# A change to a kernel

A Trainium2 kernel in raw Bass. Each change is traced through the code before it is run; then its result is given, and at the end why.

## The inputs

From the reference program:

~~~python
kernel_name = 'mk_xattn_ffn_d2_seqx_r4_d12f69'
~~~

The reference program's inputs, by name, type and shape:

~~~text
x: float32 [8, 256, 512]
ctx_2048: float32 [8, 256, 512]
L0_xattn_time_decay: float32 [512]
L0_xattn_time_first: float32 [512]
L0_ffn_sw1: float32 [256, 512]
L0_ffn_swg: float32 [256, 512]
L0_ffn_sw2: float32 [512, 256]
L0_ffn_rw1: float32 [16, 256, 128]
L0_ffn_rwg: float32 [16, 256, 128]
L0_ffn_rw2: float32 [16, 128, 256]
L0_ffn_Wg: float32 [16, 512]
L0_ffn_Wdown: float32 [128, 512]
L0_ffn_Wup: float32 [512, 128]
L0_ffn_biases: float32 [16]
L1_xattn_Wh: float32 [4, 128, 128]
L1_xattn_wg_w: float32 [512, 512]
L1_xattn_wo_w: float32 [512, 512]
L1_xattn_gn_gamma: float32 [512]
L1_xattn_gn_beta: float32 [512]
L1_ffn_Wsh_up: float32 [2, 512, 256]
L1_ffn_Wsh_down: float32 [2, 256, 512]
L1_ffn_Wrt_up: float32 [16, 512, 256]
L1_ffn_Wrt_down: float32 [16, 256, 512]
L1_ffn_W_router: float32 [512, 16]
~~~

## The kernel

This version passes the check below. Parts that the changes do not touch are left out, as marked.

~~~python
from contextlib import ExitStack
import concourse.bass as bass
from concourse import mybir
F32 = mybir.dt.float32
F32R = mybir.dt.float32r
BF16 = mybir.dt.bfloat16
I32 = mybir.dt.int32
U32 = mybir.dt.uint32
ALU = mybir.AluOpType
ACT = mybir.ActivationFunctionType
AX_X = mybir.AxisListType.X
P = 128
B, S, D = 8, 256, 512
T = B * S
NT = T // P
GT = 4
GW = GT * P
NG = NT // GT
KD = D // P
LAT, HID, E0 = 128, 256, 16
TOP0 = 8
SCALE0 = 2.5
HJ = HID // P
E1 = 16
SLOTS = 2 * NT + E1 - 1
# ... lines 26 to 28 left out
    def __init__(self, sem, base=0):
        self.sem, self.base, self.n = sem, base, 0
# ... lines 31 to 34 left out
def product(pe, out, w, x, first=True, last=True):
    pe.matmul(out, w[0], x[0], start=first, stop=False)
    pe.matmul(out, w[0], x[1], start=False, stop=False)
    return pe.matmul(out, w[1], x[0], start=False, stop=last)
def whole(ap):
    return ap.bitcast(F32)
class Memory:
    def __init__(self, nc, ctx):
        self.nc, self.ctx, self.sems = nc, ctx, []
    def sb(self, name, shape, dtype=F32):
        return self.ctx.enter_context(self.nc.sbuf_tensor(name, shape, dtype))
    def pair(self, name, shape):
        return self.sb(name + "_hi", shape, F32R), self.sb(name + "_lo", shape, F32R)
    def bank(self, name, dtype=F32):
        return self.ctx.enter_context(self.nc.psum_tensor(name, [P, 512], dtype))
    def sem(self, name):
        self.sems.append(self.ctx.enter_context(self.nc.semaphore(name)))
        return self.sems[-1]
def wait_count(eng, sem, count):
    if not isinstance(count, int) or count > 0:
        eng.wait_ge(sem, count)
# ... lines 56 to 64 left out
def mix_stage(nc, kept, io):
    C_DOWN, C_SGATE, C_SUP, C_ROUTE = 0, LAT, LAT + HID, LAT + 2 * HID
    C_ALL = C_ROUTE + P
    SHIFT, U_LOW = 13.0, 64.0
    LOGIT, LOGIT_T, LATENT, HIDDEN, ROWS = 0, 1, 2, 3, 7
# ... lines 70 to 72 left out
    HALVES = 2
    with ExitStack() as ctx:
        mem = Memory(nc, ctx)
        sb, sem = mem.sb, mem.sem
        front = mem.pair("w_front", [P, KD, C_ALL])
        raw = sb("w_raw", [P, 2, C_ROUTE + E0])
# ... lines 79 to 123 left out
        x_loaded, ctx_loaded = sem("x_loaded"), sem("ctx_loaded")
        small_loaded, w_loaded = sem("small_loaded"), [sem("w_loaded_even"), sem("w_loaded_odd")]
        w_hi_ready, w_lo_ready = sem("w_hi_ready"), sem("w_lo_ready")
        set_dve, set_pool, set_act = sem("set_by_dve"), sem("set_by_pool"), sem("set_by_act")
        stats_ready, meanvar_ready, rstd_ready, vareps_ready, offset_ready, normed, turned = (
            [sem(f"{name}_{which}") for which in range(2)]
# ... lines 130 to 134 left out
        hi_ready, lo_ready = sem("xnt_hi_ready"), sem("xnt_lo_ready")
        filled, read_act, read_dve = sem("filled"), sem("read_by_act"), sem("read_by_dve")
# ... lines 137 to 142 stand in the diff
            return g * len(ACT_READS) + ACT_READS.index(fill) + 1
        def dve_read(g, fill):
            return g * len(DVE_READS) + DVE_READS.index(fill) + 1
        weight_parts = [(front[0][:, k, 0:C_ROUTE + E0], front[1][:, k, 0:C_ROUTE + E0], C_ROUTE + E0) for k in range(KD)]
        weight_parts += [(shared_down[0][:, j, :], shared_down[1][:, j, :], D) for j in range(HJ)]
        def load_weights(eng, n):
            src = io["w_front"][n * P:(n + 1) * P, :] if n < KD else io["sw2_t"][(n - KD) * P:(n - KD + 1) * P, :]
            eng.dma_start(raw[:, n % 2, 0:weight_parts[n][2]], src).then_inc(w_loaded[n % 2], 16)
        def by_chunk(ap):
            return ap.rearrange("p (c t) -> p c t", c=KD)
        def flat(ap):
# ... lines 154 to 159 left out
        def _(sp):
            x_in = io["x"].rearrange("(n p) d -> p n d", p=P)
            ctx_in = io["ctx_t"].rearrange("(c p) t -> p c t", p=P)
            def load_ctx(g):
                sp.dma_start(ctx_t[:, :, :], ctx_in[:, :, g * GW:(g + 1) * GW]).then_inc(ctx_loaded, 16)
            for g in range(NG):
                sp.dma_start(kept.x[:, g * GT:(g + 1) * GT, :], x_in[:, g * GT:(g + 1) * GT, :]
                             ).then_inc(x_loaded, 16)
                if g == 0:
                    sp.wait_ge(x_loaded, 16)
                    load_ctx(0)
                    sp.wait_ge(ctx_loaded, 16)
                sp.wait_ge(x_loaded, 16 * g + 16)
            for g in range(1, NG):
# ... lines 174 to 179 stand in the diff
        @block.gpsimd
        def _(pool):
# ... lines 182 to 189 left out
            def rstds(g, norm):
                pool.wait_ge(meanvar_ready[norm], g * GT + GT)
                pool.tensor_scalar(vareps[:, norm], meanvar[:, norm, :, 1], LN_EPS, None, ALU.add
                                   ).then_inc(vareps_ready[norm], 1)
                pool.tensor_scalar(minus_mean[:, norm], meanvar[:, norm, :, 0], -1.0, None, ALU.mult
                                   ).then_inc(vareps_ready[norm], 1)
                pool.wait_ge(vareps_ready[norm], 2 * g + 2)
                wait_count(pool, normed[norm], g * GT)
                pool.tensor_tensor(rstd[:, norm], vareps[:, norm], minus_half[:, :], ALU.pow).then_inc(rstd_ready[norm], 1)
                pool.wait_ge(rstd_ready[norm], g + 1)
                pool.tensor_tensor(offset[:, norm], minus_mean[:, norm], rstd[:, norm], ALU.mult).then_inc(offset_ready[norm], 1)
            def split_weights():
                for n, (hi, lo, width) in enumerate(weight_parts):
                    pool.wait_ge(w_hi_ready, n + 1)
                    pool.tensor_tensor(lo, raw[:, n % 2, 0:width], whole(hi), ALU.subtract).then_inc(w_lo_ready, 1)
# ... lines 205 to 211 left out
        def _(act):
# ... lines 213 to 246 left out
            def second_norm(g):
                wait_count(act, filled, (g - 1) * FILLS + ROWS)
                for i in range(GT):
                    act.wait_ge(turned[1], g * GT + i + 1)
                    act.activation(xnt[0][:, :, i * P:(i + 1) * P], by_chunk(norm_bank[i][:, :]),
                                   ACT.Copy).then_inc(hi_ready, 1)
            def logit(g):
                act.wait_ge(filled, g * FILLS + LOGIT + 1)
                act.activation(logit_t[:, :], out_bank[0][0:E0, :], ACT.Copy).then_inc(read_act, 1)
            def turned_logit_and_latent(g):
                act.wait_ge(filled, g * FILLS + LOGIT_T + 1)
                act.activation(minus_exp[:, g * GT * E0:(g + 1) * GT * E0], out_bank[1][:, 0:GT * E0],
                               ACT.Exp, scale=-1.0).then_inc(read_act, 1)
                act.wait_ge(filled, g * FILLS + LATENT + 1)
                act.activation(kept.latent[:, g * GW:(g + 1) * GW], out_bank[2][:, :], ACT.Copy).then_inc(read_act, 1)
            def squares(g, j):
                act.wait_ge(filled, g * FILLS + HIDDEN + 2 * j + 1)
                act.activation(relu2[:, j], out_bank[(HIDDEN + 2 * j) % 4][:, :], ACT.Relu).then_inc(read_act, 1)
                act.wait_ge(read_act, act_read(g, HIDDEN + 2 * j))
                act.activation(relu2[:, j], relu2[:, j], ACT.Square).then_inc(relu2_ready, 1)
            def turned_gates():
# ... lines 268 to 273 stand in the diff
                    load_weights(act, n)
                act.wait_ge(w_loaded[n % 2], 16 * (n // 2) + 16)
                hi, _, width = weight_parts[n]
                act.activation(hi, raw[:, n % 2, 0:width], ACT.Copy).then_inc(w_hi_ready, 1)
# ... lines 278 to 294 left out
                    keys(g + 1)
                normed_rows(g, 1)
# ... lines 297 to 302 stand in the diff
        @block.vector
        def _(dve):
            dve.memset(num_state[:, 0:1], 0.0)
            dve.memset(den_state[:, 0:1], 0.0)
            dve.memset(front[0][:, :, C_ROUTE + E0:C_ALL].bitcast(F32), 0.0)
            dve.memset(front[1][:, :, C_ROUTE + E0:C_ALL].bitcast(F32), 0.0).then_inc(set_dve, 1)
# ... lines 309 to 344 left out
            def denominators(g):
                first = steps.tick(dve.tensor_tensor(first_den[:, :, :], first_tokens(den[:, :, :]),
# ... lines 347 to 353 left out
            def numerators(g):
                first = steps.tick(dve.tensor_tensor(first_num[:, :, :], first_tokens(num[:, :, :]),
                                                     per_row(past_one[:, :]), ALU.mult))
                dve.wait_ge(wkv, first)
                for c in range(KD):
                    last = steps.tick(dve.scalar_tensor_tensor(num[:, c], num_state[:, c * GW:(c + 1) * GW], past[:, c:c + 1],
# ... lines 360 to 409 left out
            def hidden(g, j):
# ... lines 411 to 417 left out
                dve.wait_ge(hidden_ready, g * HJ + j + 1)
# ... lines 419 to 425 left out
            for g in range(NG):
# ... lines 427 to 442 left out
                for c in range(KD):
                    add(g, c)
# ... lines 445 to 453 stand in the diff
        @block.tensor
        def _(pe):
            pe.wait_ge(set_pool, 4)
            pe.wait_ge(set_dve, 1)
            def turn(g, which):
                for i in range(GT):
# ... lines 460 to 462 left out
                    elif which == 0:
                        wait_count(pe, key_ready, (g - 1) * GT + i + 3)
                        wait_count(pe, lo_ready, (g - 2) * GT + i + 1)
# ... lines 466 to 474 left out
            def turn_y(g, c):
                pe.wait_ge(y_ready, g * HALVES + c // 2 + 1)
                wait_count(pe, y_added, g * KD + c - 1)
                wait_count(pe, lo_ready, g * GT)
# ... lines 479 to 557 left out
            rows(NG - 1)
    return mem.sems
# ... lines 560 to 565 stand in the diff
    C_ALL = 2 * HID + HJ * LAT
    SPLIT_LAG, DOWN_LAG = 2, 4
# ... lines 568 to 576 stand in the diff
        relu2 = sb("expert_relu2", [P, 2, GW])
        prod = sb("expert_prod", [P, 2, GW])
        hid = sb("expert_hid", [P, 4, GW])
        hidp = mem.pair("expert_hidp", [P, 4, GW])
# ... lines 581 to 641 stand in the diff
                act.activation(hidp[0][:, m % 4], hid[:, m % 4], ACT.Copy).then_inc(hid_hi, 1)
            def pair_of_experts(e, last=False):
                for m in range(2 * HALVES):
                    n = e * HALVES + m
                    act.wait_ge(gate_filled, n + 1)
                    wait_count(act, relu2_ready, n - 1)
                    act.activation(relu[:, m % 2], gate_bank[m % 2][:, :], ACT.Relu).then_inc(relu_done, 1)
                    if m >= SPLIT_LAG or not starts(e):
                        hi(n - SPLIT_LAG, m - SPLIT_LAG)
                    act.wait_ge(relu_done, n + 1)
                    wait_count(act, prod_ready, n - 1)
                    act.activation(relu2[:, m % 2], relu[:, m % 2], ACT.Square).then_inc(relu2_ready, 1)
                    if m % HALVES == DOWN_LAG and not (last and m > HALVES):
# ... lines 655 to 660 stand in the diff
                pair_of_experts(e)
# ... lines 662 to 677 stand in the diff
            def lo(n, m):
                dve.wait_ge(hid_hi, n + 1)
                dve.tensor_tensor(hidp[1][:, m % 4], hid[:, m % 4], whole(hidp[0][:, m % 4]),
                                  ALU.subtract).then_inc(hid_lo, 1)
            def pair_of_experts(e, last=False):
                for m in range(2 * HALVES):
                    n = e * HALVES + m
                    dve.wait_ge(relu2_ready, n + 1)
                    dve.wait_ge(up_filled, n + 1)
                    wait_count(dve, hid_ready, n - 1)
                    dve.tensor_tensor(prod[:, m % 2], up_bank[m % 2][:, :], relu2[:, m % 2],
                                      ALU.mult).then_inc(prod_ready, 1)
                    if m >= SPLIT_LAG or not starts(e):
                        lo(n - SPLIT_LAG, m - SPLIT_LAG)
# ... lines 692 to 701 stand in the diff
                pair_of_experts(e)
# ... lines 703 to 708 stand in the diff
            for g in range(NG):
                done = pe.matmul(acc[g][:, :], zeros[:, 0:P], zeros[:, :], start=True, stop=True)
            done.then_inc(acc_opened, 1)
# ... lines 712 to 719 stand in the diff
                product(pe, up_bank[m % 2][:, :], [w[:, C_UP + j * P:C_UP + (j + 1) * P] for w in wp[i]],
                        x).then_inc(up_filled, 1)
            def down(n, m):
                m = m % (2 * HALVES)
                i, g, j = m // HALVES, m % HALVES // HJ, m % HJ
                w = [t[:, C_DOWN + j * LAT:C_DOWN + (j + 1) * LAT] for t in wp[i]]
# ... lines 726 to 729 left out
                done.then_inc(down_done, 1)
            def pair_of_experts(e):
                for m in range(2 * HALVES):
                    n = e * HALVES + m
                    if m % HALVES == 0:
                        pe.wait_ge(w_lo, e + m // HALVES + 1)
                    up(n, m)
                    if m >= DOWN_LAG or not starts(e):
                        down(n - DOWN_LAG, m - DOWN_LAG)
# ... lines 739 to 742 left out
            for m in range(2 * HALVES - DOWN_LAG, 2 * HALVES):
                down((E0 - 2) * HALVES + m, m)
    return mem.sems
class Split:
    def __init__(self, mem, name, parts, raw=None, loaded=None):
        self.parts = parts
        self.raw = raw if raw is not None else mem.sb(name + "_raw", [P, len(parts), max(p[3] for p in parts)])
        self.first_loaded, self.rest_loaded = loaded or (mem.sem(name + "_first_loaded"), mem.sem(name + "_rest_loaded"))
# ... lines 751 to 761 stand in the diff
            if n == 0:
                act.wait_ge(self.first_loaded, 16)
            if n == 1:
                act.wait_ge(self.rest_loaded, 16 * (len(self.parts) - 1))
            act.activation(self.parts[n][1], self.raw_part(n), ACT.Copy).then_inc(self.hi_ready, 1)
    def on_pool(self, pool, parts):
        for n in parts:
            _, hi, lo, _ = self.parts[n]
            pool.wait_ge(self.hi_ready, n + 1)
            pool.tensor_tensor(lo, self.raw_part(n), whole(hi), ALU.subtract).then_inc(self.lo_ready, 1)
    def on_vector(self, dve, parts):
        for n in parts:
            _, hi, lo, _ = self.parts[n]
            dve.wait_ge(self.hi_ready, n + 1)
            dve.tensor_tensor(lo, self.raw_part(n), whole(hi), ALU.subtract).then_inc(self.lo_ready, 1)
class Norm:
# ... lines 778 to 790 left out
    def on_pool(self, pool, n):
        wait_alone(pool, self.meanvar_ready, n * GT + GT, self.passed)
        pool.tensor_scalar(self.vareps[:, :], self.meanvar[:, :, 1], self.eps, None, ALU.add).then_inc(self.vareps_ready, 1)
        pool.wait_ge(self.vareps_ready, n + 1)
        wait_count(pool, self.normed, n * GT)
        pool.tensor_tensor(self.rstd[:, :], self.vareps[:, :], self.minus_half[:, :], ALU.pow).then_inc(self.rstd_ready, 1)
# ... lines 797 to 808 left out
class RouterNorm:
# ... lines 810 to 830 left out
        part = slice(g * GT, (g + 1) * GT)
# ... lines 832 to 841 left out
    def row_on_vector(self, dve, x, n, out):
        dve.tensor_scalar(out, x[:, n, :], self.meanvar[:, n, 0:1], self.rstd[:, n:n + 1],
                          ALU.subtract, ALU.mult).then_inc(self.normed[n // GT], 1)
def query_stage(nc, kept, io):
    FILLS = 2 * KD
# ... lines 847 to 865 stand in the diff
        block = ctx.enter_context(nc.Block())
        def by_chunk(ap):
            return ap.rearrange("p (c t) -> p c t", c=KD)
# ... lines 869 to 892 stand in the diff
                    act.activation(xnt[0][:, g % 2, :, i * P:(i + 1) * P], by_chunk(turn_bank[i % 2][:, :]),
                                   ACT.Copy).then_inc(hi_ready, 1)
            def outputs(g, fills):
                part = bass.ds(g * GW, GW)
                for m in fills:
# ... lines 898 to 921 stand in the diff
                    dve.tensor_tensor(row, row, row_bank[i % 2][:, :], ALU.add).then_inc(row_added, 1)
                    if i > 0:
                        wait_alone(dve, row_added, g * GT + i, kept.passed)
                        norm.stats_on_vector(dve, g, i - 1, kept.x[:, g * GT + i - 1, :])
                wait_alone(dve, row_added, g * GT + GT, kept.passed)
                norm.stats_on_vector(dve, g, GT - 1, kept.x[:, g * GT + GT - 1, :])
                norm.meanvar_on_vector(dve, g)
                for i in range(GT):
                    wait_count(dve, turned, (g - 1) * GT + i + 1)
                    norm.rows_on_vector(dve, i, kept.x[:, g * GT + i, :], xn[:, i, :])
                for i in range(GT):
                    part = slice(i * P, (i + 1) * P)
                    dve.wait_ge(hi_ready, g * GT + i + 1)
                    dve.tensor_tensor(xnt[1][:, g % 2, :, part], by_chunk(turn_bank[i % 2][:, :]),
                                      whole(xnt[0][:, g % 2, :, part]), ALU.subtract).then_inc(lo_ready, 1)
            rows(0)
            with dve.Fori(1, NG) as g:
# ... lines 939 to 950 stand in the diff
                    pe.wait_ge(norm.normed, g * GT + i + 1)
                    wait_count(pe, lo_ready, g * GT + i - 1)
# ... lines 953 to 956 left out
            def outputs(g, fills):
                pe.wait_ge(lo_ready, g * GT + GT)
                pe.wait_ge(split.lo_ready, len(split.parts))
                for m in fills:
# ... lines 961 to 964 left out
                    else:
                        for k in range(KD):
                            col = (m - KD) * P
                            done = product(pe, out_bank[m % 4][:, :], [w[:, k, col:col + P] for w in w_gate],
                                           [x[:, g % 2, k, :] for x in xnt], first=(k == 0), last=(k == KD - 1))
                    done.then_inc(filled, 1)
            def both(g):
                sums(g)
                outputs(g - 1, range(0, 6))
                turns(g)
# ... lines 975 to 982 stand in the diff
    H2 = S // 2
    MASKED = S + H2
# ... lines 985 to 995 stand in the diff
        valuep = mem.pair("valuep", [P, 2, B, P])
        scores = sb("scores", [P, MASKED])
        att = sb("att", [P, MASKED])
        attp = mem.pair("attp", [P, 2, S])
        key_bank = [mem.bank(f"key{i}") for i in range(2)]
# ... lines 1001 to 1007 stand in the diff
        value_turned, value_hi, value_lo = sem("value_turned"), sem("value_hi"), sem("value_lo")
# ... lines 1009 to 1012 left out
        def part(g):
# ... lines 1014 to 1020 stand in the diff
        @block.gpsimd
# ... lines 1022 to 1030 stand in the diff
                    pool.tensor_copy(w_head[n][:, :], whole(w_all[n][:, bass.ds(h * P, P)])).then_inc(w_slot, 1)
            place_weights(0)
            with pool.Fori(1, KD) as h:
# ... lines 1034 to 1041 stand in the diff
                else:
                    act.wait_ge(ctx_loaded, h * 16)
                wait_count(act, key_filled, h * NG)
                for g in range(NG):
                    act.activation(ctxp[0][:, part(g)], ctx_raw[:, part(g)], ACT.Copy).then_inc(ctx_hi, 1)
            def read_keys(h):
                for g in range(NG):
# ... lines 1049 to 1052 left out
                    act.activation(keys[:, part(g)], key_bank[g % 2][:, :], ACT.Copy).then_inc(keys_read, 1)
            def queries(h):
                wait_count(act, scored, h * 2)
                for g in range(NG):
                    act.activation(queryp[0][:, part(g)], kept.queries[:, h, part(g)], ACT.Copy).then_inc(query_hi, 1)
            def values(h):
                for g in range(NG):
# ... lines 1060 to 1062 left out
                    act.activation(valuep[0][:, :, 2 * g:2 * g + 2, :].rearrange("p t b d -> p b t d"),
                                   value_bank[g % 2][:, :].rearrange("p (b t d) -> p b t d", b=2, t=2),
                                   ACT.Copy).then_inc(value_hi, 1)
# ... lines 1066 to 1087 left out
        def _(dve):
# ... lines 1089 to 1147 left out
        def _(pe):
# ... lines 1149 to 1156 left out
            def head(h, more):
                for g in range(NG):
                    pe.wait_ge(keys_read, h * NG + g + 1)
                    wait_count(pe, value_lo, h * NG + g - 1)
                    for i in range(GT):
                        col = g * GW + i * P
# ... lines 1163 to 1197 left out
def output_stage(nc, kept, io):
    GN_EPS = 1e-3
    with ExitStack() as ctx:
        mem = Memory(nc, ctx)
        sb, sem = mem.sb, mem.sem
        w_out = mem.pair("w_out", [P, KD, D])
        split = Split(mem, "out_w", [(io["wo"][k * P:(k + 1) * P, :], w_out[0][:, k], w_out[1][:, k], D) for k in range(KD)],
                      raw=kept.router_norm.rows[1])
        norm = Norm(mem, "out_norm", GN_EPS, kept.passed)
# ... lines 1207 to 1213 left out
        row_bank = [mem.bank(f"row4{i}") for i in range(4)]
        small_loaded = sem("gamma_loaded")
        turned, y_read, z_ready, z_hi, z_lo = sem("turned4"), sem("y_read"), sem("z_ready"), sem("z_hi"), sem("z_lo")
        row_filled, row_added = sem("row4_filled"), sem("row4_added")
# ... lines 1218 to 1221 left out
        def _(pool):
# ... lines 1223 to 1237 left out
        def _(sp):
# ... lines 1239 to 1245 left out
        def _(act):
# ... lines 1247 to 1274 left out
        def _(dve):
# ... lines 1276 to 1329 left out
        def _(pe):
            def turns(g):
                for c in range(KD):
                    wait_count(pe, y_read, (g - 1) * KD + c + 1)
                    for i in range(GT):
                        if c == 0:
                            pe.wait_ge(norm.normed, g * GT + i + 1)
                        done = pe.transpose(turn_bank[c][:, i * P:(i + 1) * P], yn[:, i, c * P:(c + 1) * P], kept.ident[:, :])
                    done.then_inc(turned, 1)
            def rows(g):
                pe.wait_ge(split.lo_ready, KD)
                for i in range(GT):
# ... lines 1342 to 1347 left out
                    done.then_inc(row_filled, 1)
# ... lines 1349 to 1353 left out
def route_stage(nc, kept, io):
    NH = 2 * HID // P
    CU, CD = KD * HID, HJ * D
    RING, SETS, BEFORE, LAST = 4, 4, 2, NG - 1
    with ExitStack() as ctx:
        mem = Memory(nc, ctx)
        sb, sem = mem.sb, mem.sem
        w_up, w_down, w_route, xnt_late, hid = kept.w_shup, kept.w_shdown, kept.w_route, kept.xnt_late, kept.hid
        hidp = mem.pair("hid5p", [P, NH, GW])
        logit_t = hid[0:E1, 0]
        logits = sb("logits5", [P, NT, E1])
        probs = sb("probs5", [P, NT, E1])
        total_exp = sb("total_exp", [P, NT])
        top8, index8 = sb("top8_5", [P, NT, 8]), sb("index8", [P, NT, 8], U32)
        route_gate, route_row = sb("route_gate", [P, 2, NT]), sb("route_row", [P, 2, NT], I32)
        slot_token, slot_expert, slot_place = (sb(n, [P, SLOTS], I32) for n in ("slot_token", "slot_expert", "slot_place"))
        slot_limit = sb("slot_limit", [P, E1], I32)
        expert_no, slot_no, lane_no = sb("expert_no", [P, E1]), sb("slot_no", [P, SLOTS]), sb("lane_no", [P, P])
        tile_ends, tile_no, row_no = sb("tile_ends", [P, NT + 1]), sb("tile_no", [P, NT]), sb("row_no", [P, 1])
        keep = sb("keep", [P, E1, NT])
# ... lines 1374 to 1384 left out
        split, router = kept.shared_split, kept.router_norm
# ... lines 1386 to 1394 left out
        w_slot = [hid[:, :, :].rearrange("p n t -> p (n t)"), sb("slot_w_up", [P, CU])[:, :]]
        picks = kept.picks
# ... lines 1397 to 1402 left out
        row_bank = [mem.bank(f"row5{i}") for i in range(2)]
        norm_bank = turn_bank + row_bank
        set_pool = sem("set5_pool")
        turned, hi_ready, lo_ready = sem("turned5"), sem("xn3t_hi"), sem("xn3t_lo")
# ... lines 1407 to 1409 left out
        row_filled, row_added = sem("row5_filled"), sem("row5_added")
# ... lines 1411 to 1413 left out
        w_loaded, w_ready = sem("rt_w_loaded"), sem("rt_w_ready")
# ... lines 1415 to 1425 left out
        def flat(ap):
# ... lines 1427 to 1436 left out
        def _(sp):
# ... lines 1438 to 1442 left out
            for e in range(E1):
# ... lines 1444 to 1449 left out
                if e >= RING:
                    last = sp.value_load(slot_limit[0:1, e - RING:e - RING + 1], min_val=1, max_val=SLOTS)
# ... lines 1452 to 1462 left out
        def _(pool):
# ... lines 1464 to 1498 left out
        def _(act):
# ... lines 1500 to 1560 left out
        def _(dve):
# ... lines 1562 to 1584 left out
            def along(ap, n, axis):
                shape = list(ap.shape)
                shape.insert(axis, n)
                return ap.unsqueeze(axis).to_broadcast(shape)
            def best(g):
# ... lines 1590 to 1592 left out
                for j in range(g * GT, (g + 1) * GT):
                    last = step.tick(dve.max(top8[:, j], logits[:, j]))
# ... lines 1595 to 1756 left out
        def _(pe):
# ... lines 1758 to 1819 left out
            def up(s, i):
# ... lines 1821 to 1825 left out
                for j in range(HJ):
                    for k in range(KD):
                        col = k * HID + j * P
# ... lines 1829 to 1891 left out
def build(nc, io):
    kept = Kept()
    with ExitStack() as ctx:
        mem = Memory(nc, ctx)
        kept.gate_dram = nc.dram_tensor("gate_scratch", [E0, T], F32).ap()
        kept.xn_dram = nc.dram_tensor("xn_scratch", [T, D], F32).ap()
        kept.y_dram = nc.dram_tensor("y_scratch", [SLOTS * P, D], F32).ap()
        kept.passed = mem.sem("passed")
        kept.x = mem.sb("x_rows", [P, NT, D])
# ... lines 1901 to 1916 stand in the diff
            kept.w_route = route.pair("w_route", [P, KD, P])
            kept.w_shup, kept.w_shdown = route.pair("w_shup", [P, KD, D]), route.pair("w_shdown", [P, KD, D])
            kept.xnt_late = route.pair("xn3t_late", [P, KD, T // 2])
            kept.hid = route.sb("hid5", [P, 2, GW])
            with ExitStack() as raw_ctx:
                kept.shared_raw = Memory(nc, raw_ctx).sb("shared_w_raw", [P, 1 + 2 * KD, D])
            kept.picks = route.sb("picks", [P, 4, 2, D])
            kept.shared_rest = route.sb("shared_w_rest", [P, D])
            kept.shared_loaded = route.sem("shared_w_first_loaded"), route.sem("shared_w_rest_loaded")
            kept.shared_split = Split(
                route, "shared_w",
                [(io["w_router"].rearrange("(k p) e -> p k e", p=P), kept.w_route[0][:, :, 0:E1], kept.w_route[1][:, :, 0:E1],
                  KD * E1)]
                + [(io["wsh_up"][k * P:(k + 1) * P, :], kept.w_shup[0][:, k], kept.w_shup[1][:, k], D) for k in range(KD)]
                + [(io["wsh_down"][j * P:(j + 1) * P, :], kept.w_shdown[0][:, j], kept.w_shdown[1][:, j], D)
                   for j in range(2 * HID // P)],
                raw=kept.shared_raw, loaded=kept.shared_loaded)
            kept.router_norm, kept.pad_set = RouterNorm(route), route.sem("pad5_set")
# ... lines 1935 to 1973 left out
def kernel(**inputs):
# ... lines 1975 to 1977 left out
    arrays, io = {}, {}
    for name, a in layouts(inputs).items():
        arrays["in_" + name] = a
        io[name] = nc.dram_tensor("in_" + name, a.shape, mybir.dt.from_np(a.dtype), kind="ExternalInput").ap()
    io["out"] = nc.dram_tensor("out_rows", [T, D], F32, kind="ExternalOutput").ap()
# ... lines 1983 to 1985 left out
~~~

## The check

Each version is built for the chip and then run in the instruction-level simulator with its race detector on. The run must end, and the outputs must be finite and agree with the reference within bounds. A version can fail by a data race, a semaphore race, a deadlock, NaN or inf, wrong values, a read of memory that it has not written, or a refusal by the build. The simulator fills memory that was never written with NaN and refuses most reads of bytes that still belong to an earlier tile.

## Change 1, to the kernel above

~~~diff
--- before.py
+++ after.py
@@ -137,6 +137,7 @@
         relu2_ready, hidden_ready = sem("relu2_ready"), sem("hidden_ready")
         gate_ready, gate_turned, gate_t_ready = sem("gate_ready"), sem("gate_turned"), sem("gate_t_ready")
         gate_stored = sem("gate_stored")
+        lat_hi, lat_lo = sem("latent_hi"), sem("latent_lo")
         dve_moe, dve_gates = sem("dve_moe_steps"), sem("dve_gates_steps")
         block = ctx.enter_context(nc.Block())
         def act_read(g, fill):
@@ -174,6 +175,8 @@
                 sp.wait_ge(v_read, g)
                 load_ctx(g)
                 sp.wait_ge(ctx_loaded, g * 16 + 16)
+            for i in range(2):
+                load_expert(sp, kept, io, i, i)
             sp.wait_ge(gate_t_ready, NG)
             sp.dma_start(kept.gate_dram.rearrange("e (g t) -> e g t", g=NG), gate_t).then_inc(gate_stored, 16)
             sp.wait_ge(gate_stored, 16)
@@ -268,6 +271,13 @@
                 for n in range(NG):
                     act.wait_ge(gate_turned, n + 1)
                     act.activation(gate_t[:, n], gate_bank[n][0:E0, :], ACT.Copy).then_inc(gate_t_ready, 1)
+            def latent_hi():
+                act.wait_ge(kept.w_loaded[0], 16)
+                act.activation(kept.expert_w0[0][:, :], kept.expert_raw[:, 0], ACT.Copy).then_inc(kept.w_hi, 1)
+                act.wait_ge(read_act, act_read(NG - 1, LATENT))
+                for g in range(NG):
+                    part = slice(g * GW, (g + 1) * GW)
+                    act.activation(kept.latp[0][:, part], kept.latent[:, part], ACT.Copy).then_inc(lat_hi, 1)
             def weight_hi(n):
                 if n > 1:
                     act.wait_ge(w_lo_ready, n - 1)
@@ -297,6 +307,7 @@
             second_norm(NG - 1)
             logit(NG - 1)
             turned_logit_and_latent(NG - 1)
+            latent_hi()
             squares(NG - 1, 0)
             squares(NG - 1, 1)
             turned_gates()
@@ -445,9 +456,20 @@
                 statistics(g, 1)
                 if g > 0:
                     add_rows(g - 1)
+            def latent_lo():
+                dve.wait_ge(kept.w_hi, 1)
+                dve.tensor_tensor(kept.expert_w0[1][:, :], kept.expert_raw[:, 0], whole(kept.expert_w0[0][:, :]),
+                                  ALU.subtract).then_inc(kept.w_lo, 1)
+                for g in range(NG):
+                    part = slice(g * GW, (g + 1) * GW)
+                    dve.wait_ge(lat_hi, g + 1)
+                    done = dve.tensor_tensor(kept.latp[1][:, part], kept.latent[:, part],
+                                             whole(kept.latp[0][:, part]), ALU.subtract)
+                done.then_inc(lat_lo, 1)
             split_rows(NG - 1)
             gates_of(0, NG - 2)
             gates_of(NG - 1, NG - 1)
+            latent_lo()
             hidden(NG - 1, 0)
             hidden(NG - 1, 1)
             add_rows(NG - 1)
@@ -560,6 +582,9 @@
 def clear(pool, sems):
     for sem in sems:
         pool.sem_clear(sem)
+def load_expert(eng, kept, io, e, i):
+    eng.dma_start(kept.expert_raw[:, i, :], io["experts"][bass.ds(e, 1)].rearrange("o p m -> (o p) m")
+                  ).then_inc(kept.w_loaded[i], 16)
 def latent_moe_stage(nc, kept, io):
     HALVES = NG * HJ
     C_UP, C_GATE, C_DOWN = 0, HID, 2 * HID
@@ -568,9 +593,8 @@
     with ExitStack() as ctx:
         mem = Memory(nc, ctx)
         sb, sem = mem.sb, mem.sem
-        latp = mem.pair("latent_p", [P, T])
-        raw = sb("expert_raw", [P, 2, C_ALL])
-        wp = [mem.pair(f"expert_w{i}", [P, C_ALL]) for i in range(2)]
+        latp, raw, query_w = kept.latp, kept.expert_raw, kept.query_split
+        wp = [kept.expert_w0, mem.pair("expert_w1", [P, C_ALL])]
         gates = sb("expert_gates", [P, 2, T])
         zeros = sb("expert_zeros", [P, GW], BF16)
         relu = sb("expert_relu", [P, 2, GW])
@@ -581,61 +605,58 @@
         acc = [mem.bank(f"acc{g}") for g in range(NG)]
         up_bank = [mem.bank(f"up{i}") for i in range(2)]
         gate_bank = [mem.bank(f"gate{i}") for i in range(2)]
-        w_loaded = [sem("expert_w_even"), sem("expert_w_odd")]
+        w_loaded, w_hi, w_lo = kept.w_loaded, kept.w_hi, kept.w_lo
         gates_loaded = [sem("expert_gates_even"), sem("expert_gates_odd")]
-        acc_read = sem("acc_read")
+        acc_hi, acc_lo = sem("acc_hi"), sem("acc_lo")
         zeros_set, acc_opened = sem("zeros_set"), sem("acc_opened")
-        lat_hi, lat_lo = sem("latent_hi"), sem("latent_lo")
-        w_hi, w_lo = sem("expert_w_hi"), sem("expert_w_lo")
         gate_filled, up_filled, down_done = sem("gate_filled"), sem("up_filled"), sem("down_done")
         relu_done, relu2_ready = sem("relu_done"), sem("expert_relu2_ready")
         prod_ready, hid_ready, hid_hi, hid_lo = sem("prod_ready"), sem("hid_ready"), sem("hid_hi"), sem("hid_lo")
         block = ctx.enter_context(nc.Block())
-        def load(eng, e, i):
-            eng.dma_start(raw[:, i, :], io["experts"][bass.ds(e + i, 1)].rearrange("o p m -> (o p) m")
-                          ).then_inc(w_loaded[i], 16)
+        def load_gates(eng, e, i):
             eng.dma_start(gates[:, i, :], kept.gate_dram[bass.ds(e + i, 1), :].to_broadcast([P, T])
                           ).then_inc(gates_loaded[i], 16)
         @block.sync
         def _(sp):
-            load(sp, 0, 0)
-            load(sp, 0, 1)
+            load_gates(sp, 0, 0)
+            load_gates(sp, 0, 1)
+            query_w.load(sp)
+            kept.ogate_split.load(sp)
             with sp.Fori(1, E0 // 2) as pair:
                 e = 2 * pair
                 for i in range(2):
                     wait_alone(sp, w_lo, e + i - 1, kept.passed)
                     wait_alone(sp, hid_ready, (e + i - 1) * HALVES, kept.passed)
-                    load(sp, e, i)
+                    load_expert(sp, kept, io, e + i, i)
+                    load_gates(sp, e, i)
         @block.gpsimd
         def _(pool):
             pool.memset(zeros[:, :], 0.0).then_inc(zeros_set, 1)
             clear(pool, kept.finished)
-            def pair_of_experts(e):
+            def pair_of_experts(e, last=False):
                 for m in range(2 * HALVES):
                     n = e * HALVES + m
                     i, g = m // HALVES, m % HALVES // HJ
                     if m % HALVES == 0:
                         pool.wait_ge(gates_loaded[i], e * 8 + 16)
+                    if m % HALVES == DOWN_LAG + 1 and last and m > HALVES:
+                        pool.wait_ge(query_w.lo_ready, 2)
+                    elif m % HALVES == DOWN_LAG + 1:
+                        pool.wait_ge(w_lo, e + i + 2)
                     pool.wait_ge(prod_ready, n + 1)
                     wait_count(pool, hid_lo, n - 3)
                     pool.tensor_tensor(hid[:, m % 4], prod[:, m % 2], gates[:, i, g * GW:(g + 1) * GW],
                                        ALU.mult).then_inc(hid_ready, 1)
             pair_of_experts(0)
-            with pool.Fori(1, E0 // 2) as pair:
+            with pool.Fori(1, E0 // 2 - 1) as pair:
                 e = 2 * pair
                 pair_of_experts(e)
+            pair_of_experts(E0 - 2, last=True)
         @block.scalar
         def _(act):
-            def latent_hi(g):
-                part = slice(g * GW, (g + 1) * GW)
-                act.activation(latp[0][:, part], kept.latent[:, part], ACT.Copy).then_inc(lat_hi, 1)
             def high_weights(e, i):
                 act.wait_ge(w_loaded[i], (e - i) * 8 + 16)
                 act.activation(wp[i][0][:, :], raw[:, i], ACT.Copy).then_inc(w_hi, 1)
-            latent_hi(0)
-            high_weights(0, 0)
-            for g in range(1, NG):
-                latent_hi(g)
             def hi(n, m):
                 act.wait_ge(hid_ready, n + 1)
                 wait_count(act, down_done, n - 3)
@@ -655,6 +676,8 @@
                         i = m // HALVES
                         wait_count(act, down_done, (e + i) * HALVES)
                         high_weights(e + i + 1, (i + 1) % 2)
+                    elif m % HALVES == DOWN_LAG:
+                        query_w.on_scalar(act, range(2))
             pair_of_experts(0)
             with act.Fori(1, E0 // 2 - 1) as pair:
                 e = 2 * pair
@@ -662,16 +685,11 @@
             pair_of_experts(E0 - 2, last=True)
             for m in range(2 * HALVES - SPLIT_LAG, 2 * HALVES):
                 hi((E0 - 2) * HALVES + m, m)
-            act.wait_ge(down_done, E0 * HALVES)
             for g in range(NG):
-                act.activation(kept.latent[:, g * GW:(g + 1) * GW], acc[g][:, :], ACT.Copy).then_inc(acc_read, 1)
+                act.wait_ge(down_done, (E0 - 1) * HALVES + (g + 1) * HJ)
+                act.activation(latp[0][:, g * GW:(g + 1) * GW], acc[g][:, :], ACT.Copy).then_inc(acc_hi, 1)
         @block.vector
         def _(dve):
-            def latent_lo(g):
-                part = slice(g * GW, (g + 1) * GW)
-                dve.wait_ge(lat_hi, g + 1)
-                dve.tensor_tensor(latp[1][:, part], kept.latent[:, part], whole(latp[0][:, part]),
-                                  ALU.subtract).then_inc(lat_lo, 1)
             def low_weights(e, i):
                 dve.wait_ge(w_hi, e + 1)
                 dve.tensor_tensor(wp[i][1][:, :], raw[:, i], whole(wp[i][0][:, :]), ALU.subtract).then_inc(w_lo, 1)
@@ -692,10 +710,8 @@
                     if m % HALVES == DOWN_LAG + 1 and not (last and m > HALVES):
                         i = m // HALVES
                         low_weights(e + i + 1, (i + 1) % 2)
-            latent_lo(0)
-            low_weights(0, 0)
-            for g in range(1, NG):
-                latent_lo(g)
+                    elif m % HALVES == DOWN_LAG + 1:
+                        query_w.on_vector(dve, range(2))
             pair_of_experts(0)
             with dve.Fori(1, E0 // 2 - 1) as pair:
                 e = 2 * pair
@@ -703,6 +719,10 @@
             pair_of_experts(E0 - 2, last=True)
             for m in range(2 * HALVES - SPLIT_LAG, 2 * HALVES):
                 lo((E0 - 2) * HALVES + m, m)
+            for g in range(NG):
+                part = slice(g * GW, (g + 1) * GW)
+                dve.wait_ge(acc_hi, g + 1)
+                dve.tensor_tensor(latp[1][:, part], acc[g][:, :], whole(latp[0][:, part]), ALU.subtract).then_inc(acc_lo, 1)
         @block.tensor
         def _(pe):
             pe.wait_ge(zeros_set, 1)
@@ -712,8 +732,6 @@
             def up(n, m):
                 i, g, j = m // HALVES, m % HALVES // HJ, m % HJ
                 x = [t[:, g * GW:(g + 1) * GW] for t in latp]
-                if isinstance(n, int) and n % HJ == 0 and n < HALVES:
-                    pe.wait_ge(lat_lo, g + 1)
                 wait_count(pe, prod_ready, n - 1)
                 product(pe, gate_bank[m % 2][:, :], [w[:, C_GATE + j * P:C_GATE + (j + 1) * P] for w in wp[i]],
                         x).then_inc(gate_filled, 1)
@@ -751,11 +769,13 @@
         self.hi_ready, self.lo_ready = mem.sem(name + "_hi_ready"), mem.sem(name + "_lo_ready")
     def raw_part(self, n):
         _, hi, _, width = self.parts[n]
-        flat = self.raw[:, n, 0:width]
+        flat = self.raw[n][:, 0:width] if isinstance(self.raw, list) else self.raw[:, n, 0:width]
         return flat.rearrange("p (k e) -> p k e", k=hi.shape[1]) if len(hi.shape) == 3 else flat
     def load(self, eng):
         for n, (src, hi, _, width) in enumerate(self.parts):
-            out = self.raw_part(n) if len(src.shape) == 3 and len(hi.shape) == 3 else self.raw[:, n, 0:width]
+            out = self.raw_part(n)
+            if len(src.shape) == 3 and len(hi.shape) == 2:
+                out = out.rearrange("p (h e) -> p h e", h=src.shape[1])
             eng.dma_start(out, src).then_inc(self.rest_loaded if n else self.first_loaded, 16)
     def on_scalar(self, act, parts):
         for n in parts:
@@ -847,19 +867,14 @@
     with ExitStack() as ctx:
         mem = Memory(nc, ctx)
         sb, sem = mem.sb, mem.sem
-        w_up, w_head, w_gate = mem.pair("w_up0", [P, D]), mem.pair("w_head", [P, D]), mem.pair("w_ogate", [P, KD, D])
-        split = Split(mem, "query_w",
-                      [(io["wup_t"], w_up[0][:, :], w_up[1][:, :], D),
-                       (io["heads"].rearrange("h p e -> p h e"), w_head[0][:, :], w_head[1][:, :], D)]
-                      + [(io["wg"][k * P:(k + 1) * P, :], w_gate[0][:, k], w_gate[1][:, k], D) for k in range(KD)])
+        w_up, w_head, w_gate, split, latp = kept.w_up0, kept.w_head, mem.pair("w_ogate", [P, KD, D]), kept.ogate_split, kept.latp
+        split.parts = [(src, w_gate[0][:, k], w_gate[1][:, k], width) for k, (src, _, _, width) in enumerate(split.parts)]
         norm = Norm(mem, "query_norm", LN_EPS, kept.passed)
-        accp = mem.pair("accp", [P, GW])
         xn = sb("xn2", [P, GT, D])
         xnt = mem.pair("xn2t", [P, 2, KD, GW])
         row_bank = [mem.bank(f"row{i}") for i in range(2)]
         turn_bank = [mem.bank(f"turn2{i}") for i in range(2)]
         out_bank = [mem.bank(f"out2{i}") for i in range(4)]
-        acc_hi, acc_lo = sem("accp_hi"), sem("accp_lo")
         row_filled, row_added = sem("row_filled"), sem("row_added")
         turned, hi_ready, lo_ready = sem("turned2"), sem("xn2t_hi"), sem("xn2t_lo")
         filled, read = sem("filled2"), sem("read2")
@@ -869,24 +884,19 @@
         @block.gpsimd
         def _(pool):
             norm.pool_start(pool)
+            split.on_pool(pool, range(len(split.parts)))
+            norm.on_pool(pool, 0)
+            norm.on_pool(pool, 1)
             clear(pool, kept.finished)
-            split.on_pool(pool, range(1))
-            norm.on_pool(pool, 0)
-            split.on_pool(pool, range(1, len(split.parts)))
-            norm.on_pool(pool, 1)
             with pool.Fori(2, NG) as g:
                 norm.on_pool(pool, g)
         @block.sync
         def _(sp):
-            split.load(sp)
-            sp.dma_start(kept.head_raw[:, :].rearrange("p (h e) -> p h e", h=KD), io["heads"].rearrange("h p e -> p h e")
-                         ).then_inc(kept.head_loaded, 16)
+            sp.dma_start(kept.mask, io["mask"]).then_inc(kept.mask_loaded, 16)
+            sp.wait_ge(split.lo_ready, len(split.parts))
             sp.dma_start(kept.ctx_raw[:, :], io["ctx_t"][0:P, :]).then_inc(kept.ctx_loaded, 16)
         @block.scalar
         def _(act):
-            def sums(g):
-                wait_count(act, row_filled, g * GT)
-                act.activation(accp[0][:, :], kept.latent[:, bass.ds(g * GW, GW)], ACT.Copy).then_inc(acc_hi, 1)
             def turned_rows(g):
                 for i in range(GT):
                     act.wait_ge(turned, g * GT + i + 1)
@@ -898,24 +908,16 @@
                     act.wait_ge(filled, g * FILLS + m + 1)
                     out = kept.queries[:, m, part] if m < KD else kept.ogate[:, m - KD, part]
                     act.activation(out, out_bank[m % 4][:, :], ACT.Copy if m < KD else ACT.Relu).then_inc(read, 1)
-            split.on_scalar(act, range(1))
-            sums(0)
-            split.on_scalar(act, range(1, len(split.parts)))
+            split.on_scalar(act, range(len(split.parts)))
             turned_rows(0)
-            sums(1)
             for g in range(1, NG):
                 outputs(g - 1, range(0, 6))
                 turned_rows(g)
-                if g + 1 < NG:
-                    sums(g + 1)
                 outputs(g - 1, range(6, FILLS))
             outputs(NG - 1, range(FILLS))
         @block.vector
         def _(dve):
             def rows(g):
-                dve.wait_ge(acc_hi, g + 1)
-                dve.tensor_tensor(accp[1][:, :], kept.latent[:, bass.ds(g * GW, GW)], whole(accp[0][:, :]),
-                                  ALU.subtract).then_inc(acc_lo, 1)
                 for i in range(GT):
                     row = kept.x[:, g * GT + i, :]
                     dve.wait_ge(row_filled, g * GT + i + 1)
@@ -939,12 +941,11 @@
                 rows(g)
         @block.tensor
         def _(pe):
-            pe.wait_ge(split.lo_ready, 1)
             def sums(g):
-                pe.wait_ge(acc_lo, g + 1)
                 for i in range(GT):
                     wait_count(pe, row_added, g * GT + i - 1)
-                    product(pe, row_bank[i % 2][:, :], [a[:, i * P:(i + 1) * P] for a in accp],
+                    col = g * GW + i * P
+                    product(pe, row_bank[i % 2][:, :], [a[:, col:col + P] for a in latp],
                             [w[:, :] for w in w_up]).then_inc(row_filled, 1)
             def turns(g):
                 for i in range(GT):
@@ -975,8 +976,7 @@
                 outputs(g - 1, range(6, FILLS))
             sums(0)
             turns(0)
-            both(1)
-            with pe.Fori(2, NG) as g:
+            for g in range(1, NG):
                 both(g)
             outputs(NG - 1, range(FILLS))
 def attention_stage(nc, kept, io):
@@ -985,11 +985,8 @@
     with ExitStack() as ctx:
         mem = Memory(nc, ctx)
         sb, sem = mem.sb, mem.sem
-        mask = sb("mask", [P, KD, MASKED])
-        w_raw, ctx_raw = kept.head_raw, kept.ctx_raw
-        w_all = mem.pair("head_w_all", [P, D])
+        mask, ctx_raw, w_all, ctxp = kept.mask, kept.ctx_raw, kept.w_head, kept.latp
         w_head = mem.pair("head_w", [P, P])
-        ctxp = mem.pair("ctxp", [P, T])
         keys = sb("keys", [P, T])
         keyp = mem.pair("keyp", [P, T])
         queryp = mem.pair("queryp", [P, T])
@@ -1001,7 +998,7 @@
         value_bank = [mem.bank(f"value{i}") for i in range(2)]
         score_bank = [mem.bank(f"score{i}") for i in range(2)]
         o_bank = [mem.bank(f"o{i}") for i in range(2)]
-        mask_loaded, w_hi, w_lo, w_slot = sem("mask_loaded"), sem("head_w_hi"), sem("head_w_lo"), sem("head_w_slot")
+        mask_loaded, w_slot = kept.mask_loaded, sem("head_w_slot")
         ctx_loaded, ctx_hi, ctx_lo = sem("ctx3_loaded"), sem("ctx3_hi"), sem("ctx3_lo")
         key_filled, keys_read, key_hi, key_lo = sem("key_filled"), sem("keys_read"), sem("key_hi"), sem("key_lo")
         query_hi, query_lo = sem("query_hi"), sem("query_lo")
@@ -1014,7 +1011,6 @@
             return slice(g * GW, (g + 1) * GW)
         @block.sync
         def _(sp):
-            sp.dma_start(mask[:, :, :], io["mask"]).then_inc(mask_loaded, 16)
             with sp.Fori(1, KD) as h:
                 sp.wait_ge(ctx_lo, h * NG)
                 sp.dma_start(ctx_raw[:, :], io["ctx_t"][bass.ds(h * P, P), :]).then_inc(ctx_loaded, 16)
@@ -1022,9 +1018,6 @@
         def _(pool):
             pool.memset(attp[0][:, 1, 0:H2].bitcast(F32), 1.0)
             pool.memset(attp[1][:, 1, 0:H2].bitcast(F32), 0.0).then_inc(ones_set, 1)
-            pool.wait_ge(w_hi, 1)
-            pool.tensor_tensor(w_all[1][:, :], w_raw[:, :], whole(w_all[0][:, :]), ALU.subtract).then_inc(w_lo, 1)
-            pool.wait_ge(w_lo, 1)
             def place_weights(h):
                 wait_count(pool, key_filled, h * NG)
                 for n in range(2):
@@ -1034,8 +1027,6 @@
                 place_weights(h)
         @block.scalar
         def _(act):
-            act.wait_ge(kept.head_loaded, 16)
-            act.activation(w_all[0][:, :], w_raw[:, :], ACT.Copy).then_inc(w_hi, 1)
             def ctx_parts(h):
                 if starts(h):
                     act.wait_ge(kept.ctx_loaded, 16)
@@ -1901,16 +1892,35 @@
         kept.ident = mem.sb("ident", [P, P])
         kept.ones = mem.sb("ones", [P, P])
         with ExitStack() as latent_ctx:
-            kept.latent = Memory(nc, latent_ctx).sb("latent", [P, T])
+            lat = Memory(nc, latent_ctx)
+            with ExitStack() as whole_ctx:
+                kept.latent = Memory(nc, whole_ctx).sb("latent", [P, T])
+            latent_lo = lat.sb("latent_p_lo", [P, T], F32R)
+            kept.latp = lat.sb("latent_p_hi", [P, T], F32R), latent_lo
+            kept.expert_raw = lat.sb("expert_raw", [P, 2, 2 * HID + HJ * LAT])
+            kept.expert_w0 = lat.pair("expert_w0", [P, 2 * HID + HJ * LAT])
+            kept.w_loaded = [lat.sem("expert_w_even"), lat.sem("expert_w_odd")]
+            kept.w_hi, kept.w_lo = lat.sem("expert_w_hi"), lat.sem("expert_w_lo")
+            kept.mask = kept.expert_raw[:, :, :].rearrange("p i m -> p (i m)").rearrange("p (h m) -> p h m", h=KD)
+            kept.mask_loaded = lat.sem("mask_loaded")
             kept.finished = mix_stage(nc, kept, io)
-            kept.finished = latent_moe_stage(nc, kept, io)
             with ExitStack() as att_ctx:
                 att = Memory(nc, att_ctx)
                 kept.queries = att.sb("queries", [P, KD, T])
                 kept.ogate = att.sb("ogate", [P, KD, T])
-                kept.head_raw, kept.ctx_raw = att.sb("head_raw", [P, D]), att.sb("ctx_raw", [P, T])
-                kept.head_loaded, kept.ctx_loaded = att.sem("head_loaded"), att.sem("first_ctx_loaded")
-                query_stage(nc, kept, io)
+                kept.w_head, kept.ctx_raw = att.pair("w_head", [P, D]), att.sb("ctx_raw", [P, T])
+                kept.ctx_loaded = att.sem("first_ctx_loaded")
+                with ExitStack() as query_ctx:
+                    query = Memory(nc, query_ctx)
+                    kept.w_up0, raw = query.pair("w_up0", [P, D]), query.sb("ogate_raw", [P, 2, D])
+                    places = [kept.ctx_raw[:, n * D:(n + 1) * D] for n in range(KD)] + [raw[:, n] for n in range(2)]
+                    kept.query_split = Split(query, "query_w", [
+                        (io["wup_t"], kept.w_up0[0][:, :], kept.w_up0[1][:, :], D),
+                        (io["heads"].rearrange("h p e -> p h e"), kept.w_head[0][:, :], kept.w_head[1][:, :], D)], raw=places[0:2])
+                    kept.ogate_split = Split(query, "ogate_w", [(io["wg"][k * P:(k + 1) * P, :], raw[:, 0], raw[:, 0], D)
+                                                                for k in range(KD)], raw=places[2:])
+                    kept.finished = latent_moe_stage(nc, kept, io)
+                    query_stage(nc, kept, io)
                 attention_stage(nc, kept, io)
         with ExitStack() as route_ctx:
             route = Memory(nc, route_ctx)
~~~

### Trace

1. Hunks in order.
- Mix stage: `lat_hi, lat_lo` are created. SP issues `load_expert` for experts 0 and 1. ACT gains `latent_hi()`, DVE gains `latent_lo()`.
- `load_expert` becomes a module function on `kept.expert_raw` and `kept.w_loaded`.
- MoE stage: `latp`, `raw`, `wp[0]` and the weight semaphores come from `kept`. SP also loads the query and ogate weights. Pool gets new waits and a peeled last pair. The ACT and DVE preambles go. Both split `query_w` in the last pair, then split `acc` straight into `latp`.
- `Split`: `raw` may be a list, and a 3-D source with a 2-D target is viewed as 3-D.
- Query stage: `accp` goes, PE reads `latp`, the mask loads into `expert_raw`, and `ctx_raw` is reloaded.
- Attention: `ctxp` is `latp`, `w_all` is `kept.w_head`, and the weight split goes.
- `build`: new tensors, new order of allocation.

2. Does `latent` share bytes with something wrong? `whole_ctx` closes before `latent_lo = lat.sb("latent_p_lo", [P, T], F32R)`, so the next request of the same 8192 bytes takes its place if the freed space is reused. That makes `latp[1]` an alias of `latent`. ACT writes the high part to a separate tensor, and DVE then runs `latp[1][:, part] = latent - hi` after `dve.wait_ge(lat_hi, g + 1)`. Same element, same access pattern, one pass in place: each value is read before it is replaced. No later line printed reads `kept.latent`.

3. Is `latent` complete when `latent_hi` reads it? `act.wait_ge(read_act, act_read(NG - 1, LATENT))` covers group 3, and earlier groups stand at lower counts of the same ACT increments. The wait also covers the same-engine pipeline.

4. Mix deadlock? SP issues `load_expert` after the context loop, whose `v_read` waits do not depend on `latent_hi`. ACT then needs only `kept.w_loaded[0] >= 16`. DVE's `latent_lo` follows `gates_of(NG - 1, NG - 1)`, and the exponent that this uses is written by ACT in `turned_logit_and_latent(NG - 1)`, before `latent_hi`. ACT's `squares` come after, and DVE's `hidden` after that. No circle forms.

5. Removed waits: PE dropped `lat_lo`, and its wait right before the first up is `w_lo >= 1`, met in mix. The lows for all groups are written before the mix block ends. The next stage clears the finished stage's semaphores at once and reallocates its SBUF, which relies on the boundary of the blocks. `lat_hi`, `lat_lo` belong to mix's `mem.sems`, so they are cleared with the rest; the shared `w_*` semaphores are not in that list and keep their counts, as MoE needs.

6. MoE counts. `HALVES` is 8. SP at pair 1 (e = 2), i = 0 waits `w_lo >= 1`: expert 0 split, slot 0 free. At i = 1 it waits 2. `high_weights(2, 0)` waits 2*8+16 = 32, the second load of slot 0; `high_weights(15, 1)` waits 14*8+16 = 128, the eighth. These agree.

7. Pool's new wait, could it lock? At e = 0, m = 5 Pool waits `w_lo >= 2`, with hid 0 to 4 done. DVE at m = 5 needs `hid_ready >= 4`, then `lo(3)` needs `hid_hi >= 4`, which ACT makes at m = 5 from `hid_ready >= 4`. Then `low_weights(1, 1)` needs `w_hi >= 2`, which ACT gave at m = 4. All are met without hid 5.
At m = 13 Pool waits `w_lo >= 3`. ACT at m = 12 waits `down_done >= 8`, done by PE at n = 11 from `hid_lo >= 8`, and the load of expert 2, for which SP needs `hid_ready >= 8` and `w_lo >= 1`. All precede hid 13.
A middle pair, e = 6, shifts every number by 6 experts. Last pair, e = 14: m = 5 waits 16, the total. m = 13 takes the first branch and waits `query_w.lo_ready >= 2`.

8. Who makes that 2? ACT at last m = 12 takes the `elif` (the first condition excludes it) and runs `on_scalar(range(2))`, waiting `first_loaded >= 16` and `rest_loaded >= 16*(2-1)`. DVE at m = 13 waits `hi_ready` 1 and 2. SP loaded both before its loop. Met.

9. Tail of MoE. ACT waits `down_done >= 120 + 2*(g+1)`, reads `acc[g]` and overwrites `latp[0]` group g. Downs run in order of n, with g = m%8//2, so expert 15's two downs into `acc[0]` are n = 120 and 121. Do later ups still read that part? Up 120 and 121 precede their downs on PE, and the Trainium skill says matmuls start and complete in program order. For g = 3 the count is 128, the last. While ACT reads `acc[0]`, PE may still write `acc[2]` or `acc[3]`: separate banks, so no collision. DVE reads `acc[g]` only after `acc_hi >= g + 1`, when ACT is on another bank, and has one PSUM input and one SBUF input, which is legal.

10. Split list. `raw[n][:, 0:width]` is [P, 512]. The heads source is 3-D [P, 4, 128] and its high part is 2-D, so the target is viewed as "p h e". `shared_split` part 0 keeps the 3-D `raw_part`. ogate uses `places[2:]`, four entries for four parts; `rest_loaded` totals 48 and `on_scalar` waits 16*(4-1). The placeholder `raw[:, 0]` has the 2-D shape that `load` needs, and `split.parts` is replaced before any split.

11. Query stage. Pool splits four ogate parts first, fed by ACT's first instructions, then `norm.on_pool(0)` and (1). PE's `sums(0)` needs neither. Later `outputs(0)` waits `lo_ready >= 4`. SP overwrites `ctx_raw` only after `lo_ready >= 4`; its other two pieces were consumed in MoE. `kept.mask` is 4*384 = 1536 elements, equal to 2*768, and expert 15's raw was last read in MoE. `w_up0` was split in MoE, so dropping `split.lo_ready >= 1` on PE loses nothing.

12. Attention: `w_all` is already written by ACT and DVE in MoE, and `latp` is last read by query's PE. The dropped `w_lo` and `head_loaded` waits go with their producers. `mask_loaded` gets one 16 under its new owner.

13. Space in MoE, in bytes: x, ident, ones 33792; lat 16384+6144+6144 = 28672; att 65536+4096+8192 = 77824; query 8192; stage 6144+16384+1024+4096*3+8192+16384 = 60416. The total is 208896. The Trainium skill gives 224 KiB less 16 KiB, about 208 KiB, so about 3,900 remain. Query: 148480 + 16384 + 8192 + 32768 = 205824 plus the small Norm tensors, whose sizes are left out. Attention: 140288 + 65536 = 205824. Mix grows by 20480, and its tensor lines are left out, so that total cannot be formed.

14. Semaphores: `lat` adds five and mix two, MoE loses five net, the splits add four, and query, att and attention lose six. The net is zero. The five in `lat` go uncleared after attention; how freed numbers are reused is not printed.

15. Weighing: nothing printed fails. The riskiest new access is the overwrite of `latp` at MoE's tail, closed by `act.wait_ge(down_done, (E0 - 1) * HALVES + (g + 1) * HJ)` with PE's order, and by `dve.wait_ge(acc_hi, g + 1)`. Remaining doubt lies in mix's unseen space and in semaphore reuse. The forecast is a pass.

Verdict before the run: it passes the check (chance of passing: 77 in 100).

### Result

The version failed with a data race.

~~~text
RaceCondition: Single-core race (core 0)
READ(ogate) without proper synchronization with prior op WRITE(shared_w_raw) that updates shared_w_rest_loaded to 32, but this READ only waited on shared_w_rest_loaded >= 0. The prior op is SDMA packets on HWDGE queue of SP (qSPDynamicHW) engines 0,1,2,3,4,5,6,7,8,9,10,11,12,13,14,15 (#58 on engine 0).
Prior Instruction I-5215 :  SP DMACopy out=[dt.float32@shared_w_raw_set+1024:[[4608, 128], [1, 512]]] in=[dt.float32@in_wsh_up_set+65536:[[512, 128], [1, 512]]] queue=qSPDynamicHW mode=Copy oob_is_err=True cce_op=AluOpType.bypass single_packet=False ant_dge_precooked=True  update:S[shared_w_rest_loaded]+=16
Current Instruction I-5401 : DVE TensorTensor wait:S[z_lo]>=1 out=[dt.float32@z_set:[[1024, 128], [1, 512]]] in=[dt.float32@yt_set:[[1024, 128], [1, 512]], dt.float32@ogate_set+4096:[[8192, 128], [1, 512]]] op=AluOpType.mult  update:S[z_ready]++1
~~~

## Trying a fix

The message names DVE's `ogate` read, which carries only the wait for `z_lo`, and SP's write of `wsh_up` part 2, raising `shared_w_rest_loaded` to 32. By printed sizes, `ogate` formerly spanned bytes 74752-107520 and `shared_w_raw` began at 107520. Change 1 enlarged `lat` from 8192 to 28672, moving `ogate` to 95232-128000; element 4096 there and element 1024 of `shared_w_raw` both start at 111616. `RouterNorm`, likely from 125952, meets its tail too. The output stage needs disjoint space. `expert_w0` dies before queries are written, so ending its reservation after mix puts `ogate` at 89088-121856. Allocating `shared_w_raw` after `w_route` puts it at 37888-56320, below `queries`. A wait would not preserve gate values for reading; padding would cost route space.

~~~diff
--- before.py
+++ after.py
@@ -1899,10 +1899,11 @@
             kept.latp = lat.sb("latent_p_hi", [P, T], F32R), latent_lo
             kept.expert_raw = lat.sb("expert_raw", [P, 2, 2 * HID + HJ * LAT])
-            kept.expert_w0 = lat.pair("expert_w0", [P, 2 * HID + HJ * LAT])
             kept.w_loaded = [lat.sem("expert_w_even"), lat.sem("expert_w_odd")]
             kept.w_hi, kept.w_lo = lat.sem("expert_w_hi"), lat.sem("expert_w_lo")
             kept.mask = kept.expert_raw[:, :, :].rearrange("p i m -> p (i m)").rearrange("p (h m) -> p h m", h=KD)
             kept.mask_loaded = lat.sem("mask_loaded")
-            kept.finished = mix_stage(nc, kept, io)
+            with ExitStack() as first_ctx:
+                kept.expert_w0 = Memory(nc, first_ctx).pair("expert_w0", [P, 2 * HID + HJ * LAT])
+                kept.finished = mix_stage(nc, kept, io)
             with ExitStack() as att_ctx:
                 att = Memory(nc, att_ctx)
@@ -1926,11 +1927,11 @@
             route = Memory(nc, route_ctx)
             kept.w_route = route.pair("w_route", [P, KD, P])
-            kept.w_shup, kept.w_shdown = route.pair("w_shup", [P, KD, D]), route.pair("w_shdown", [P, KD, D])
-            kept.xnt_late = route.pair("xn3t_late", [P, KD, T // 2])
-            kept.hid = route.sb("hid5", [P, 2, GW])
             with ExitStack() as raw_ctx:
                 kept.shared_raw = Memory(nc, raw_ctx).sb("shared_w_raw", [P, 1 + 2 * KD, D])
             kept.picks = route.sb("picks", [P, 4, 2, D])
             kept.shared_rest = route.sb("shared_w_rest", [P, D])
+            kept.w_shup, kept.w_shdown = route.pair("w_shup", [P, KD, D]), route.pair("w_shdown", [P, KD, D])
+            kept.xnt_late = route.pair("xn3t_late", [P, KD, T // 2])
+            kept.hid = route.sb("hid5", [P, 2, GW])
             kept.shared_loaded = route.sem("shared_w_first_loaded"), route.sem("shared_w_rest_loaded")
             kept.shared_split = Split(
~~~

The raw weights end at 56320, where `queries` begins, and `ogate` ends 4096 bytes below `RouterNorm`. Route's total stays unchanged and MoE's falls by 6144. The expert weights remain reserved through mix; in MoE only unwritten `queries` share their bytes. The main risk is a left-out split that writes the first `w_shup` parts before the attention output, likely kept in `queries`, has been read. Hidden query-stage faults also remain possible, but a pass is likelier. Chance of passing: 77 in 100.

The patched version passed the check.

The pass confirms that the new layout removes the overlap; it was not run on a chip. This cures the fault, gives up no part of the change and adds no wait. "A wait would not preserve gate values for reading" holds for a wait by DVE for the load; SP holding the load until after the gate reads would preserve them from this load. `RouterNorm`'s place and attention output in `queries` are guesses at left-out lines. No run tested a hunk alone.

## Why change 1 failed

A tensor read after its context closes keeps its values only if no write to another tensor on its bytes can land before its last read. The rule comes from the code's allocation and the message. Before the change `shared_w_raw` began exactly where `ogate` ended, so placement, with no semaphore, protected the read. A chip could be harmed (not run): where the DMA lands before the read, DVE multiplies by weights instead of gates.

The trace in hindsight. Step 13 added up sizes for MoE, query and attention, but formed no addresses and never laid `route_ctx` over them. Step 1 noted "new order of allocation", and no later step followed it past `attention_stage`. The unwritten assumption was that `ogate` dies when `att_ctx` closes.

The printed code gave warning. `output_stage` uses `raw=kept.router_norm.rows[1]`, so it runs after `RouterNorm(route)`, with `att_ctx` already closed. `ogate` is filled in the query stage as a ReLU gate. The unchanged route tensors before `shared_w_raw` sum to 73728 bytes, the same as the old `latent`, `queries` and `ogate` together: an exact fit, which 20480 more bytes below had to break.

Step 15's "nothing printed fails" is false: the printed sizes put `ogate` on `shared_w_raw`. Its remaining doubt, mix's space and semaphore reuse, missed this place. Step 13's 28672 bytes for `lat` is right, and the new place of `ogate` follows from it. The counts in steps 6 to 9 have no bearing on this fault.

To carry over. When a change grows or reorders allocations below a tensor that is read after its context closes, compute its new byte range and lay it against every tensor later allocated from the same base. An overlap does harm only where the other tensor can be written before the last read: in the passing version `xn3t_late` lies on the bytes of `ogate`. A fitting total says nothing about overlap.
